# A change to a kernel

A Trainium2 kernel in raw Bass. Each change is traced through the code before it is run; then its result is given, and at the end why.

## The inputs

From the reference program:

~~~python
kernel_name = 'mk_gnn_resnorm_d2_gnn_r8_3acd85'
~~~

The reference program's inputs, by name, type and shape:

~~~text
x: float32 [12500, 32]
src: int32 [400000]
dst: int32 [400000]
edge_attr_32: float32 [400000, 32]
L0_gnn_W1: float32 [32, 32]
L0_gnn_att_s1: float32 [2, 16]
L0_gnn_att_d1: float32 [2, 16]
L0_gnn_b1: float32 [32]
L0_gnn_ea1: float32 [1]
L0_gnn_W2: float32 [32, 32]
L0_gnn_att_s2: float32 [2, 16]
L0_gnn_att_d2: float32 [2, 16]
L0_gnn_b2: float32 [32]
L0_gnn_W3: float32 [32, 32]
L0_gnn_att_s3: float32 [1, 32]
L0_gnn_att_d3: float32 [1, 32]
L0_gnn_b3: float32 [32]
L1_gnn_W1: float32 [96, 64]
L1_gnn_b1: float32 [64]
L1_gnn_W2: float32 [64, 32]
L1_gnn_b2: float32 [32]
~~~

## The kernel

This version passes the check below. Parts that the changes do not touch are left out, as marked.

~~~python
import concourse.bass as bass
from concourse import mybir
from contextlib import ExitStack
N_NODES, N_EDGES, F = 12500, 400000, 32
HID = 64
P = 128
NT = 98
NP = P * NT
NQ = 4
L = 512
SQ = 32
W = L // SQ
NB = 4
NI = 196 // NB
NC = 196
Q = NC * L
EP = NQ * Q
EL = EP + NP
ROW = F + 2
OW = F + 4
BIG = float(2 ** 126)
TU = 7
NU = NT // TU
# ... lines 24 to 27 left out
HALF = NC // 2
ROUND = float(3 * 2 ** 22)
def need(eng, sem, value):
    if isinstance(value, int) and value <= 0:
        return
    eng.wait_ge(sem, value)
def build(nc, I, out):
# ... lines 35 to 37 left out
    with ctx:
        ctx.enter_context(nc.allow_non_contiguous_dma(reason="small parameter and index loads"))
        def dram(name, shape, dt):
            return nc.dram_tensor(name, shape, dt, kind="Internal").ap()
        def sb(name, shape, dt=fp32):
            return ctx.enter_context(nc.sbuf_tensor(name, shape, dt))
        def sem(name):
            return ctx.enter_context(nc.semaphore(name))
        def view(t, offset, dims, parts=P, p0=0):
            row = 1
            for n in t.shape[1:]:
                row *= n
            return bass.AP(tensor=t, offset=offset + p0 * row, ap=[[row, parts]] + dims)
        dstp = I["dst"]
        rrow = dram("rrow", (EP, 1), bf16)
        startd = dram("startd", (NP + P,), fp32)
# ... lines 54 to 60 stand in the diff
        ones = sb("ones", [P, P])
        qsel = sb("qsel", [P, P], bf16)
        nid = sb("nid", [P, NT])
        x_nm = sb("x_nm", [P, NT, F])
        x1_nm = sb("x1_nm", [P, NT, F])
        idx_all = sb("idx_all", [P, NC + NB, W], i32)
        start_nm = sb("start_nm", [P, NT])
        end_nm = sb("end_nm", [P, NT])
        has_nm = sb("has_nm", [P, NT])
        hasb_nm = sb("hasb_nm", [P, NT])
        cross_nm = sb("cross_nm", [P, NT, 3])
        last_nm = sb("last_nm", [P, NT], i32)
        scat_nm = sb("scat_nm", [P, NT], i32)
        tmp_a = sb("tmp_a", [P, NT])
# ... lines 75 to 84 stand in the diff
        att_col = [sb(f"att_col{l}", [P, 1]) for l in range(3)]
        w_as = [sb(f"w_as{l}", [P, P]) for l in range(3)]
        same_head = [sb(f"same_head{h}", [P, P]) for h in (1, 2)]
        ad_sel = sb("ad_sel", [NQ, 2, P])
        w_node = [sb(f"w_node{l}", [P, 4, ROW]) for l in range(3)]
# ... lines 90 to 98 stand in the diff
        d0f = sb("d0f", [112, TU])
        rowbuf = sb("rowbuf", [P, 2, TU, L], i32)
        rowidx = sb("rowidx", [P, 2, TU], i32)
        nid_half = sb("nid_half", [P, NT])
        sign_sum = sb("sign_sum", [P, NT])
# ... lines 104 to 110 stand in the diff
        r_sb = [sb(f"r_sb{b}", [P, L]) for b in range(2)]
        adf = [sb(f"adf{b}", [P, L]) for b in range(2)]
        u_sb = sb("u_sb", [P, L])
        pc = sb("pc", [P, L])
        mb = [sb(f"mb{b}", [P, L + 1]) for b in range(2)]
        s_b = [sb(f"s_b{b}", [P, L]) for b in range(2)]
# ... lines 117 to 124 stand in the diff
        sidx = [sb(f"sidx{b}", [P, TU], i32) for b in range(2)]
        ng = [sb(f"ng{b}", [P, TU, OW]) for b in range(2)]
# ... lines 127 to 138 left out
        std = sb("std", [P, TU])
        xn = [sb(f"xn{b}", [P, TU, F]) for b in range(2)]
# ... lines 141 to 151 stand in the diff
            "cnta", "cntb", "pdiag", "pbc", "ready", "wpe", "ticks2", "tickl")}
        E = {n: sem("e_" + n) for n in (
            "ld0", "ld1", "pr", "rs", "pad", "tin", "adf", "pas", "u", "lm", "mbc", "mb", "mn", "dif", "exp",
# ... lines 155 to 161 stand in the diff
        def tick(eng, which):
            eng.sem_inc(S[which], 1)
        block = ctx.enter_context(nc.Block())
        def chunk_rows(rows, v):
            t = rows.rearrange("(v p j) w -> v p (j w)", p=P, j=W)
            return t[v, :, :] if isinstance(v, int) else t[bass.ds(v, 1), :, :].rearrange("v p k -> (v p) k")
        def chunk_tile(t, k):
            row = 1
            for n in t.shape[1:]:
                row *= n
            return bass.AP(tensor=t, offset=0, ap=[[row, P], [1, k]])
        def quarters(rows, v):
# ... lines 174 to 181 stand in the diff
            n_par = [0]
            def par(o, i):
                eng.dma_start(o, i).then_inc(S["par"], 16)
                n_par[0] += 1
            eng.dma_start(d0i[:, :], bass.AP(tensor=dstp.tensor, offset=LEAD, ap=[[TU * L, 112], [L, TU]])).then_inc(S["d0"], 16)
            for k in range(8):
                at = k * HALF * L
                eng.dma_start(dt_[:, k, :], bass.AP(tensor=dstp.tensor, offset=LEAD + at - 1, ap=[[L, HALF], [1, L + 1]]))\
                   .then_inc(S["tiles"], 16)
            eng.dma_start(headidx[:, :], bass.AP(tensor=dstp.tensor, offset=LEAD, ap=[[Q, NQ], [1, 1]])).then_inc(S["hd"], 16)
            eng.wait_ge(S["const"], 4)
            for l in range(3):
                par(w_in[l][:, :], I[f"L0_gnn_W{l + 1}"])
                par(bias[l][:, :], I[f"L0_gnn_b{l + 1}"].partition_broadcast(P))
                att_s, att_d = I[f"L0_gnn_att_s{l + 1}"], I[f"L0_gnn_att_d{l + 1}"]
                heads, ch = att_d.shape
                for q in range(NQ):
                    par(att_col[l][q * F:(q + 1) * F, :], att_s.rearrange("a (c b) -> (a c) b", b=1))
                for h in range(2):
                    o = w_att[l][h * ch:(h + 1) * ch, F + h:F + h + 1] if heads == 2 else w_att[l][:, F + h:F + h + 1]
# ... lines 202 to 218 stand in the diff
            eng.wait_ge(S["startw"], 32)
            eng.dma_start(end_nm[:, :], startd[1:NP + 1].rearrange("(p t) -> p t", t=NT)).then_inc(S["endr"], 16)
            eng.wait_ge(S["rw"], 1)
            for k in range(8):
                at = (k % 2) * HALF * NQ * L + (k // 2) * L
                eng.dma_start(bass.AP(tensor=rrow.tensor, offset=at, ap=[[NQ * L, HALF], [1, L]]), rbf[:, k, :]).then_inc(S["rw"], 16)
            def load_r(v, b, s):
                eng.dma_start(r_in[b][:, :], quarters(rrow, v)).then_inc(s, 16)
            def load_gat(layer, v, b):
# ... lines 228 to 230 left out
                eng.dma_start(ad[b][:, :, :].rearrange("q e h -> q (e h)"), quarters(aux[0:EP, :], v)).then_inc(E[f"ld{b}"], 16)
                load_r(v, b, E[f"ld{b}"])
            wide_v = auxx.rearrange("(p e) c -> p (e c)", p=P)
            def node(step):
                n0 = step * NU
                if step:
                    if step < 4:
                        src = bass.AP(tensor=state.tensor, offset=(EP - NQ * L + L - 1) * OW, ap=[[0, P], [L * OW, 3], [1, OW]])
                        for b in range(2):
                            eng.wait_ge(E[f"st{b}"], done_st(step - 1))
                        eng.dma_start(ends[:, :, :], src).then_inc(D["ends"], 16)
                    else:
                        src = bass.AP(tensor=vmax.tensor, offset=(EP - NQ * L + L - 1) * F, ap=[[0, P], [L * F, 3], [1, F]])
                        for b in range(2):
                            eng.wait_ge(M[f"st{b}"], done_st(0))
# ... lines 246 to 267 stand in the diff
                eng.wait_ge(D["head"], 16 * (step + 1))
                for b in range(2):
                    eng.wait_ge(D[f"s{b}"], (step + 1) * NU // 2 * TU * 16)
                if step < 3:
# ... lines 272 to 278 stand in the diff
                node(layer)
                if layer == 0:
# ... lines 281 to 283 left out
                def steps(v, b):
                    if not isinstance(v, int) or v + 2 < NC:
# ... lines 286 to 292 stand in the diff
                steps(1, 1)
                fill_x(0)
                with eng.Fori(1, NC // 2 - 1) as i:
                    steps(i * 2, 0)
                    steps(i * 2 + 1, 1)
                    fill_x(i)
# ... lines 299 to 309 stand in the diff
            load_mlp(0, 0)
            load_mlp(1, 1)
            load_mlp(2, 0)
            load_mlp(3, 1)
            with eng.Fori(1, NI - 1) as i:
                for k in range(NB):
                    load_mlp(i * NB + k, k % 2)
            for v in range(NC - NB, NC):
                load_mlp(v, v % 2)
            node(4)
            eng.wait_ge(D["xn"], 5 * NU)
# ... lines 321 to 326 left out
            eng.wait_ge(S["fill"], 64)
            eng.wait_ge(S["wide"], NC // 2 * 16)
            for b in range(2):
                eng.wait_ge(M[f"st{b}"], done_st(0))
                eng.wait_ge(D[f"tst{b}"], TST[4])
        @block.gpsimd
        def _(eng):
# ... lines 334 to 336 left out
            eng.memset(wide[:, :], -BIG).then_inc(S["const"], 1)
            eng.memset(tail_f[:, :], float(EP)).then_inc(S["const"], 1)
            eng.iota(nid[:, :], pattern=[[1, NT]], base=0, channel_multiplier=NT,
                     allow_small_or_imprecise_dtypes=True).then_inc(S["const"], 1)
# ... lines 341 to 347 stand in the diff
            eng.affine_select(out=ident[:, :], in_=ident[:, :], compare_op=ALU.not_equal, fill=1.0,
                              base=0, pattern=[[-1, P]], channel_multiplier=1).then_inc(S["blk"], 1)
            eng.affine_select(out=qsel[:, :].rearrange("p (q f) -> p q f", q=NQ),
                              in_=qsel[:, :].rearrange("p (q f) -> p q f", q=NQ), compare_op=ALU.not_equal, fill=1.0,
                              base=0, pattern=[[-1, NQ], [0, F]], channel_multiplier=1).then_inc(S["blk"], 1)
            for h in range(2):
                o = ad_sel[:, h, :].rearrange("k (q a i) -> k q a i", q=NQ, a=2)
                eng.affine_select(out=o, in_=o, compare_op=ALU.not_equal, fill=1.0, base=-2 * h,
# ... lines 356 to 363 left out
            def search(u, b):
# ... lines 365 to 367 left out
                for t in range(TU):
                    eng.indirect_dma_start(rowbuf[:, b, t, :], None, dst_rows,
                                           bass.IndirectOffsetOnAxis(ap=rowidx[:, b, t:t + 1], axis=0)).then_inc(S[f"row{b}"], 16)
# ... lines 371 to 375 left out
            def gather_nodes(step, u, b):
                n = (step - 1) * NU + u
                need(eng, D["gidx"], n + 1)
                need(eng, D["xn"], step * NU + u - 1)
                tick(eng, "tickp")
                src = state if step < 4 else vmax
                for t in range(TU):
                    eng.indirect_dma_start(ng[b][:, t, 0:(OW if step < 4 else F)], None, src[:, :],
                                           bass.IndirectOffsetOnAxis(ap=gidx[b][:, t:t + 1], axis=0)).then_inc(D[f"g{b}"], 16)
# ... lines 385 to 397 stand in the diff
                if step:
                    for b in range(2):
                        if step < 4:
                            eng.wait_ge(E[f"st{b}"], done_st(step - 1))
                        else:
                            eng.wait_ge(M[f"st{b}"], done_st(0))
                if step == 0:
                    eng.wait_ge(S["fill"], 64)
                if step == 3:
                    eng.wait_ge(S["wide"], NC // 2 * 16)
                if step == 4:
                    gather_nodes(step, 0, 0)
                    gather_nodes(step, 1, 1)
                    with eng.Fori(1, NU // 2) as i:
                        gather_nodes(step, i * 2, 0)
                        gather_nodes(step, i * 2 + 1, 1)
                    return
                if step:
                    gather_nodes(step, 0, 0)
                    with eng.Fori(0, NU // 2 - 1) as i:
                        gather_nodes(step, i * 2 + 1, 1)
                        scatter_nodes(step, i * 2, 0)
                        gather_nodes(step, i * 2 + 2, 0)
                        scatter_nodes(step, i * 2 + 1, 1)
                    gather_nodes(step, NU - 1, 1)
                    scatter_nodes(step, NU - 2, 0)
                    scatter_nodes(step, NU - 1, 1)
                else:
                    with eng.Fori(0, NU // 2) as i:
                        scatter_nodes(step, i * 2, 0)
                        scatter_nodes(step, i * 2 + 1, 1)
                for b in range(2):
# ... lines 430 to 450 stand in the diff
            node(3)
            gather_pass(3)
            node(4)
        def gathered(pass_, i):
            return i * (W // 2 * 16) + (pass_ * NI + 1) * (W // 2 * 16)
        @block.tensor
        def _(eng):
# ... lines 458 to 467 left out
            def node(step):
                def rows(u, b):
                    n = step * NU + u
                    need(eng, D["xn"], n + 1)
                    need(eng, D["xt"], n)
                    for k, t in enumerate((0, TU - 4)):
                        last = eng.transpose(p_t[:, k * P:(k + 1) * P],
                                             xn[b][:, t:t + 4, :].rearrange("p t f -> p (t f)"), ident[:, :])
                    last.then_inc(D["pt"], 1)
# ... lines 477 to 484 stand in the diff
                with eng.Fori(1, NU // 2) as i:
                    rows(i * 2, 0)
                    rows(i * 2 + 1, 1)
            def restart_row(b):
                return eng.matmul(p_r[b][:, :], qsel[0:NQ, :], r_in[b][:, :], start=True, stop=True)
            for layer in range(3):
                node(layer)
                def front(i, k):
                    v, b = i * NB + k, k % 2
                    n = v + layer * NC
                    need(eng, E[f"ld{b}"], (v - b) * 16 + (layer * NC * 16 + 32))
                    need(eng, E["mn"], n - 1)
                    tick(eng, "tickt")
                    restart_row(b).then_inc(E["pr"], 1)
                    need(eng, E["adf"], n)
                    for h in range(2):
                        last = eng.matmul(p_ad[:, :], ad_sel[:, h, :], view(ad[b], h, [[2, L]], parts=NQ), start=(h == 0), stop=(h == 1))
                    last.then_inc(E["pad"], 1)
                def source(i, k):
# ... lines 504 to 507 left out
                    eng.matmul(p_as[:, :], w_as[layer][:, :], h_sb[b][:, :], start=True, stop=True).then_inc(E["pas"], 1)
                front(0, 0)
                front(0, 1)
                source(0, 0)
                for k in range(2, NB):
                    front(0, k)
                    source(0, k - 1)
                with eng.Fori(1, NI) as i:
                    for k in range(NB):
# ... lines 517 to 553 stand in the diff
                return eng.activation(o, i, ACT.Copy)
            eng.dma_start(idx_all[:, :, :], I["src"]).then_inc(S["src"], 16)
            eng.wait_ge(S["samples"], 1)
            with eng.Fori(0, NU) as i:
                for t in range(TU):
                    one = lambda x: x[:, bass.ds(i * TU + t, 1)]
                    eng.activation(view(x1_nm, 2 * SAMPLES, [[1, SAMPLES]]), view(x1_nm, SAMPLES, [[1, SAMPLES]]), ACT.Sign,
                                   scale=-1.0, bias=one(nid_half), accum_out=one(sign_sum)).then_inc(S["sums"], 1)
                    eng.wait_ge(S["sums"], i * TU + (t + 1))
            eng.wait_ge(S["src"], 16)
            for k in range(NB):
                copy(idx[k][:, :], idx_all[:, k, :]).then_inc(S["aidx"], 1)
            eng.wait_ge(S["par"], N_PAR * 16)
            eng.activation(ea_s[:, 1:2], ea_s[:, 0:1], ACT.Tanh).then_inc(S["act0"], 1)
            def next_idx(v, k):
                src = idx_all[:, v + NB, :] if isinstance(v, int) else idx_all[:, bass.ds(v + NB, 1), :].rearrange("p c k -> p (c k)")
                copy(idx[k][:, :], src).then_inc(S["aidx"], 1)
            def node(step):
                def indices(u, b, which):
                    t, src = (gidx, last_nm) if which == "gidx" else (sidx, scat_nm)
# ... lines 574 to 580 left out
                def math(u, b):
                    n = step * NU + u
                    m = n - NU
                    if step in (1, 2, 3):
                        need(eng, D["dif"], m + 1)
# ... lines 586 to 588 left out
                        need(eng, D["zmin"], m + 1)
                        eng.activation(e_sb[:, :, :], z2[:, :, :], ACT.Exp).then_inc(D["zexp"], 1)
# ... lines 591 to 605 stand in the diff
                    math(u, b)
                if step == 0:
                    for u in range(2):
                        both(u, u)
                    with eng.Fori(1, NU // 2) as i:
# ... lines 611 to 628 left out
            for layer in range(3):
# ... lines 630 to 632 left out
                def restart(i, k):
# ... lines 634 to 637 left out
                    copy(r_sb[b][:, :], p_r[b][:, :]).then_inc(E["rs"], 1)
# ... lines 639 to 643 left out
                def exps(i, k):
                    n = i * NB + (layer * NC + k)
                    need(eng, E["dif"], n + 1)
                    eng.activation(xw[:, 0, :], xw[:, 0, :], ACT.Exp).then_inc(E["exp"], 1)
                    eng.activation(pc[:, :], xw[:, 1, :], ACT.Exp).then_inc(E["exp"], 1)
                def ends_out(i, k):
# ... lines 650 to 653 left out
                    copy(view(o_sb[b], F, [[2, 2], [OW, W], [1, 2]]), view(dm_t, 0, [[W * SQ, 2], [SQ, W], [16, 2]])).then_inc(E["dm"], 1)
# ... lines 655 to 657 left out
                    eng.dma_start(chunk_rows(state, v), chunk_tile(o_sb[b], W * OW)).then_inc(E[f"st{b}"], 16)
# ... lines 659 to 678 left out
            node(3)
            def rs(v, b):
# ... lines 681 to 690 stand in the diff
                eng.dma_start(chunk_rows(vmax, v), chunk_tile(o_sb[b], W * F)).then_inc(M[f"st{b}"], 16)
            def mlp(i, k, refill=True):
# ... lines 693 to 701 stand in the diff
            for k in range(NB):
                mlp(0, k)
            with eng.Fori(1, NI - 1) as i:
# ... lines 705 to 708 left out
            store(NC - 1, 1)
            node(4)
        @block.vector
        def _(eng):
# ... lines 713 to 730 left out
            for a in range(TU):
                last = v_.tensor_scalar(view(x1_nm, a * 112, [[1, 112]], parts=112), ident[0:112, 0:112], d0f[:, a:a + 1], None, ALU.mult)
            last.then_inc(S["pdiag"], 1)
# ... lines 734 to 737 left out
            def find_row(u, b, base):
# ... lines 739 to 741 left out
                v_.tensor_scalar(cnt_a[:, b, :], sums, 0.5, SAMPLES / 2 - 1, ALU.mult, ALU.add).then_inc(S["tickv"], 1)
# ... lines 743 to 745 left out
                v_.tensor_scalar(rowidx[:, b, :], cnt_a[:, b, :], float(LEAD // L), None, ALU.add).then_inc(S["cnta"], 1)
            def count_b(u, b, base):
                need(eng, S[f"row{b}"], (u - b) * (TU * 8) + TU * 16)
                tick(eng, "ticks2")
                for t in range(TU):
                    at = u * TU + t
# ... lines 752 to 756 left out
                v_.scalar_tensor_tensor(o, cnt_a[:, b, :], float(L), cnt_b[:, b, :], ALU.mult, ALU.add).then_inc(S["cntb"], 1)
                need(eng, S["cntb"], u + 1)
            def restarts(k, base):
# ... lines 760 to 762 left out
                v_.tensor_scalar(o, o, 2 * BIG, -BIG, ALU.mult, ALU.add).then_inc(S["tickv"], 1)
# ... lines 764 to 774 left out
            eng.wait_ge(S["par"], N_PAR * 16)
            for l in range(3):
# ... lines 777 to 779 left out
                last = v_.tensor_copy(w_att[l][:, 0:F], ident[0:F, 0:F])
            last.then_inc(S["wrep"], 1)
# ... lines 782 to 802 left out
            for q in range(NQ):
                last = v_.memset(rbf[0:1, 2 * q, 0:1], -BIG)
            last.then_inc(S["rw"], 1)
# ... lines 806 to 838 left out
            def node(step):
                n0 = step * NU
                K = CHAIN[step]
                base0 = nchain[0]
                def chunk(u, b):
# ... lines 844 to 849 left out
                    def part(t, w=None):
                        if w is None:
                            return t[:, u * TU:(u + 1) * TU] if isinstance(u, int) else t[:, bass.ds(u * TU, TU)]
                        return t[:, u * TU:(u + 1) * TU, :] if isinstance(u, int) else t[:, bass.ds(u * TU, TU), :]
                    n = n0 + u
                    if step:
                        need(eng, D[f"g{b}"], ((step - 1) * NU // 2) * TU * 16 + ((u - b) * (TU * 8) + TU * 16))
                        if isinstance(u, int) and u == 0:
                            eng.wait_ge(D["ends"], 16 * step)
                        tick(eng, "ticks2")
# ... lines 860 to 873 stand in the diff
                    G = ng[b]
                    def coef(i):
                        return view(k4, i * 2 * TU, [[2, TU], [1, 2], [0, 16]])
                    if step < 4:
                        lk(v_.tensor_copy(m4[:, 0, :, :], G[:, :, F + 2:OW]))
                        cr = part(cross_nm, 1)
                        cross_b = bass.AP(tensor=cr.tensor, offset=cr.offset, ap=[[NT * 3, P], [1, 3], [3, TU], [0, 2]])
                        lk(v_.tensor_tensor(m4[:, 1:4, :, :], cross_b, view(ends, F + 2, [[OW, 3], [0, TU], [1, 2]]), ALU.min))
                        lk(v_.tensor_reduce(nm[:, :, :].rearrange("p t h -> p (t h)"), view(m4, 0, [[1, 2 * TU], [2 * TU, 4]]), AX.X, ALU.max))
                        v_.tensor_tensor(m4[:, :, :, :].rearrange("p a t h -> p a (t h)"), m4[:, :, :, :].rearrange("p a t h -> p a (t h)"),
                                         view(nm, 0, [[0, 4], [1, 2 * TU]]), ALU.subtract).then_inc(D["dif"], 1)
# ... lines 885 to 904 left out
                    if step in (1, 2):
# ... lines 906 to 909 left out
                        v_.tensor_scalar(xn[b][:, :, :], z[:, :, :], -3.0, None, ALU.max).then_inc(D["xn"], 1)
# ... lines 911 to 928 left out
                    v_.tensor_scalar(row1[:, :], row1[:, :], 1.0 / F, LN_EPS, ALU.mult, ALU.add).then_inc(D["var"], 1)
                    need(eng, D["std"], (step - 3) * NU + u + 1)
                    lk(v_.reciprocal(row2[:, :], std[:, :]))
                    if step == 3:
                        lk(v_.tensor_tensor(xn[b][:, :, :], z[:, :, :], view(row2, 0, [[1, TU], [0, F]]), ALU.mult))
                        v_.tensor_copy(part(x1_nm, 1), xn[b][:, :, :]).then_inc(D["xn"], 1)
                    else:
                        v_.tensor_tensor(part(x1_nm, 1), z[:, :, :], view(row2, 0, [[1, TU], [0, F]]), ALU.mult).then_inc(D["xn"], 1)
# ... lines 937 to 944 left out
            for layer in range(3):
                node(layer)
# ... lines 947 to 949 left out
                def lead(i, k):
                    b = k % 2
# ... lines 952 to 958 stand in the diff
                    v_.tensor_tensor_scan(adf[b][:, :], r_sb[b][:, :], p_ad[:, :], adf[1 - b][:, L - 1:L], ALU.min, ALU.max).then_inc(E["adf"], 1)
                def logits(i, k):
                    b = k % 2
                    n = i * NB + (layer * NC + k)
                    need(eng, E["pas"], n + 1)
                    need(eng, E["adf"], n + 1)
                    v_.tensor_tensor(u_sb[:, :], adf[b][:, :], p_as[:, :], ALU.add).then_inc(E["u"], 1)
                    need(eng, E["u"], n + 1)
                    v_.scalar_tensor_tensor(xw[:, 0, :], u_sb[:, :], slope, u_sb[:, :], ALU.mult, ALU.max).then_inc(E["lm"], 1)
                    v_.tensor_copy(mb[b][:, 0:1], mb[1 - b][:, L:L + 1]).then_inc(E["mbc"], 1)
                    need(eng, E["lm"], n + 1)
                    need(eng, E["mbc"], n + 1)
                    v_.tensor_tensor_scan(mb[b][:, 1:L + 1], r_sb[b][:, :], xw[:, 0, :], mb[b][:, 0:1], ALU.min, ALU.max).then_inc(E["mb"], 1)
                    need(eng, E["mb"], n + 1)
                    v_.tensor_tensor(xw[:, 1, :], mb[b][:, 0:L], p_r[b][:, :], ALU.min).then_inc(E["mn"], 1)
                    need(eng, E["mn"], n + 1)
                    v_.tensor_tensor(xw[:, :, :], xw[:, :, :], view(mb[b], 1, [[0, 2], [1, L]]), ALU.subtract).then_inc(E["dif"], 1)
                def sums(i, k):
# ... lines 977 to 979 left out
                    v_.tensor_tensor_scan(d_b[b][:, :], pc[:, :], xw[:, 0, :], d_b[1 - b][:, L - 1:L], ALU.mult, ALU.add).then_inc(E["d"], 1)
                    need(eng, E["d"], n + 1)
                    v_.tensor_tensor(xw[:, 0, :], xw[:, 0, :], h_sb[b][:, :], ALU.mult).then_inc(E["ph"], 1)
                    need(eng, E["ph"], n + 1)
                    v_.tensor_tensor_scan(s_b[b][:, :], pc[:, :], xw[:, 0, :], s_b[1 - b][:, L - 1:L], ALU.mult, ALU.add).then_inc(E["s"], 1)
                    need(eng, E["dm"], n)
                    v_.transpose(dm_t[:, 0, :, :], view(d_b[b], 0, [[1, W], [W, SQ]])).then_inc(E["td"], 1)
                    v_.transpose(dm_t[:, 1, :, :], view(mb[b], 1, [[1, W], [W, SQ]])).then_inc(E["tm"], 1)
                    need(eng, E["s"], n + 1)
                    need(eng, E[f"st{b}"], (v - b) * 8 + layer * NC * 8)
                    v_.transpose(view(o_sb[b], 0, [[OW, W], [1, SQ]]), view(s_b[b], 0, [[1, W], [W, SQ]])).then_inc(E["ts"], 1)
# ... lines 991 to 1007 left out
            eng.wait_ge(E["ts"], 3 * NC)
            eng.wait_ge(E["tm"], 3 * NC)
# ... lines 1010 to 1031 stand in the diff
                need(eng, M[f"st{b}"], (v - b) * 8)
                v_.transpose(view(o_sb[b], 0, [[F, W], [1, SQ]]), view(s_b[b], 0, [[1, W], [W, SQ]])).then_inc(M["out"], 1)
            rows(0, 0)
            for k in range(NB):
                mlp(0, k)
            with eng.Fori(1, NI - 1) as i:
# ... lines 1038 to 1067 left out
~~~

## The check

Each version is built for the chip and then run in the instruction-level simulator with its race detector on. The run must end, and the outputs must be finite and agree with the reference within bounds. A version can fail by a data race, a semaphore race, a deadlock, NaN or inf, wrong values, a read of memory that it has not written, or a refusal by the build. The simulator fills memory that was never written with NaN and refuses most reads of bytes that still belong to an earlier tile. The race detector takes semaphore waits and drains, with what follows from them, as order. Queue order serves between TensorE's matmuls and transposes, except in the row-tile case below; on another engine it does not order a compute instruction's write after an earlier compute instruction's read, whatever the distance. It also counts as data races, when nothing orders them, two engines on one PSUM bank and 32-partition quadrant, reads included; two matmuls from different row tiles of one tiling mode into one bank and quadrant; and two Pool instructions in which different Q7 cores both read or both write the same 16 partitions, the cores being counted from each operand's start partition. A wait on an engine's compute instruction covers its earlier compute instructions. Most reads of SBUF or PSUM bytes last written under another tensor's name are refused, padding included.

## Change 1, to the kernel above

~~~diff
--- before.py
+++ after.py
@@ -54,7 +54,9 @@
         table = dram("table", (NP, F), fp32)
         adtable = dram("adtable", (NP, 2), fp32)
         aux = dram("aux", (EL, 2), fp32)
-        auxx = dram("auxx", (EL, F), fp32)
+        tablex = dram("tablex", (NP, HID), fp32)
+        adx = dram("adx", (NP, HID), fp32)
+        auxx = dram("auxx", (EL, HID), fp32)
         state = dram("state", (EP, OW), fp32)
         vmax = dram("vmax", (EP, F), fp32)
         ident = sb("ident", [P, P])
@@ -75,10 +77,10 @@
         tmp_b = sb("tmp_b", [P, NT])
         tmp_c = sb("tmp_c", [P, NT])
         tmp_d = sb("tmp_d", [P, NT])
-        wide = sb("wide", [P, 1617])
+        wide = sb("wide", [P, 2112])
         tail_f = sb("tail_f", [1, P])
         headidx = sb("headidx", [NQ, 1], i32)
-        headrow = sb("headrow", [NQ, ROW])
+        headrow = sb("headrow", [NQ, HID])
         w_in = [sb(f"w_in{l}", [F, F]) for l in range(3)]
         w_rep = [sb(f"w_rep{l}", [F, NQ, F]) for l in range(3)]
         w_att = [sb(f"w_att{l}", [F, ROW]) for l in range(3)]
@@ -90,9 +92,10 @@
         bias = [sb(f"bias{l}", [P, F]) for l in range(3)]
         bias2 = sb("bias_mlp", [P, F])
         ea_s = sb("ea_s", [P, 4])
-        w_hid = sb("w_hid", [P, 3, 2, P])
+        w_hid = sb("w_hid", [P, 2, P])
         w_out = sb("w_out", [P, 2, P])
-        b_hid = sb("b_hid", [P, 1])
+        w_x = sb("w_x", [P, 4, 2, HID])
+        b_hid = sb("b_hid", [P, 2])
         dt_ = sb("dt_", [HALF, 8, L + 1], i32)
         rbf = sb("rbf", [HALF, 8, L], bf16)
         d0i = sb("d0i", [112, TU], i32)
@@ -104,7 +107,7 @@
         cnt_a = sb("cnt_a", [P, 2, TU])
         cnt_b = sb("cnt_b", [P, 2, TU])
         idx = [sb(f"idx{k}", [P, W], i32) for k in range(NB)]
-        g = [sb(f"g{k}", [P, W, F]) for k in range(NB)]
+        g = [sb(f"g{k}", [P, W, HID]) for k in range(NB)]
         ad = [sb(f"ad{b}", [NQ, L, 2]) for b in range(2)]
         h_sb = [sb(f"h_sb{b}", [P, L]) for b in range(2)]
         r_in = [sb(f"r_in{b}", [NQ, L], bf16) for b in range(2)]
@@ -117,8 +120,10 @@
         d_b = [sb(f"d_b{b}", [P, L]) for b in range(2)]
         dm_t = sb("dm_t", [P, 2, W, SQ])
         o_sb = [sb(f"o_sb{b}", [P, W, OW]) for b in range(2)]
-        xd_in = [sb(f"xd_in{b}", [P, W, F]) for b in range(2)]
-        xs_t = [sb(f"xs_t{b}", [P, L]) for b in range(2)]
+        gx = g
+        xd_in = [sb(f"xd_in{b}", [P, W, HID]) for b in range(2)]
+        xds = [[adf[b], h_sb[b]] for b in range(2)]
+        pre = [pc, mb[0]]
         xe_t = [sb(f"xe_t{b}", [P, L]) for b in range(2)]
         hid = d_b
         gidx = [sb(f"gidx{b}", [P, TU], i32) for b in range(2)]
@@ -141,11 +146,14 @@
         xt = sb("xt", [P, 2, P])
         th = [sb(f"th{b}", [P, TU, F]) for b in range(2)]
         td = [sb(f"td{b}", [P, TU, 2]) for b in range(2)]
+        thx = [sb(f"thx{b}", [P, TU, HID]) for b in range(2)]
+        tdx = xd_in
         bank = [ctx.enter_context(nc.psum_tensor(f"bank{k}", [P, 512], fp32)) for k in range(6)]
         xw = ctx.enter_context(nc.psum_tensor("xw", [P, 2, 512], fp32))
         p_r, p_ad, p_as = bank[0:2], bank[2], bank[3]
-        p_hid, p_v, p_xd = (bank[4], bank[5]), bank[3], bank[2]
-        p_t, p_n = bank[0], bank[1]
+        p_hid, p_v = (bank[4], bank[5]), bank[3]
+        p_xd, p_xs = xw[:, 0, :], (bank[2][:, :], xw[:, 1, :])
+        p_t, p_n = bank[0], bank[1:3]
         S = {n: sem("q_" + n) for n in (
             "scat", "const", "par", "blk", "wide", "fill", "src", "tiles", "dve", "rw", "hd", "d0", "act0",
             "xload", "startw", "endr", "wrep", "wnode", "tickp", "tickv", "samples", "sums", "ticks", "tickt", "aidx", "row0", "row1",
@@ -155,7 +163,7 @@
             "d", "ph", "s", "ts", "td", "tm", "dm", "st0", "st1")}
         e_g = [[sem(f"e_g{k}{h}") for h in range(2)] for k in range(NB)]
         M = {n: sem("m_" + n) for n in (
-            "ld0", "ld1", "pr", "rs", "txd", "adf", "txs", "phid", "rel0", "rel1", "pv", "scan", "out", "st0", "st1")}
+            "ld0", "ld1", "pr", "rs", "txd", "xds", "pre", "txs", "z", "phid", "rel", "pv", "scan", "out", "st0", "st1")}
         D = {n: sem("n_" + n) for n in (
             "gidx", "sidx", "g0", "g1", "s0", "s1", "ends", "dif", "exp", "zmin", "zexp", "var", "std", "xn", "pt", "xt", "pn",
             "tb", "tst0", "tst1", "chain", "head", "headw", "out")}
@@ -174,8 +182,8 @@
             t = rows.rearrange("(v q l) w -> v q (l w)", q=NQ, l=L)
             return t[v, :, :] if isinstance(v, int) else t[bass.ds(v, 1), :, :].rearrange("v q k -> (v q) k")
         done_st = lambda layer: (layer + 1) * (NC // 2) * 16
-        N_PAR = 3 * 2 + 3 * 2 + 3 * 4 + 2 + 2 + 12 + 4
-        TST = [k * NU // 2 * 32 for k in range(4)] + [3 * NU // 2 * 32 + NU // 2 * 16]
+        N_PAR = 3 * 2 + 3 * 2 + 3 * 4 + 2 + 4 * 4
+        TST = [k * NU // 2 * 32 for k in range(5)]
         CHAIN = (0, 21, 19, 25, 17)
         @block.sync
         def _(eng):
@@ -202,17 +210,16 @@
                     par(o, att_d[h % heads:h % heads + 1, :].rearrange("a c -> c a"))
             par(bias2[:, :], I["L1_gnn_b2"].partition_broadcast(P))
             par(ea_s[:, 0:1], I["L0_gnn_ea1"].partition_broadcast(P))
-            for half in range(2):
-                par(b_hid[half * HID:(half + 1) * HID, :], I["L1_gnn_b1"].rearrange("(a b) -> a b", b=1))
-                for q in range(2):
-                    s = 2 * half + q
-                    for k in range(3):
-                        par(w_hid[s * F:(s + 1) * F, k, half, q * HID:(q + 1) * HID], I["L1_gnn_W1"][k * F:(k + 1) * F, :])
-                    par(w_out[q * HID:(q + 1) * HID, half, s * F:(s + 1) * F], I["L1_gnn_W2"])
+            for q in range(NQ):
+                at = slice(q * F, (q + 1) * F)
+                par(b_hid[at, :], I["L1_gnn_b1"].rearrange("(h k) -> k h", h=2))
+                par(w_hid[at, :, at], I["L1_gnn_W1"][2 * F:3 * F, :].rearrange("f (h k) -> f h k", h=2))
+                par(w_out[at, :, at], I["L1_gnn_W2"].rearrange("(h k) o -> k h o", h=2))
+                par(w_x[at, q, :, :], I["L1_gnn_W1"][0:2 * F, :].rearrange("(k f) o -> f k o", k=2))
             assert n_par[0] == N_PAR, n_par
             eng.dma_start(x_nm[:, :, :].rearrange("p t f -> p (t f)"), I["x"].rearrange("(p t) f -> p (t f)", t=NT)).then_inc(S["xload"], 16)
             for k in range(4):
-                eng.dma_start(aux[:, :].rearrange("(p e) c -> p (e c)", p=P)[:, k * 1617:(k + 1) * 1617], wide[:, :]).then_inc(S["fill"], 16)
+                eng.dma_start(aux[:, :].rearrange("(p e) c -> p (e c)", p=P)[:, k * 1617:(k + 1) * 1617], wide[:, 0:1617]).then_inc(S["fill"], 16)
             eng.wait_ge(S["ready"], 1)
             eng.dma_start(startd[0:NP].rearrange("(p t) -> p t", t=NT), start_nm[:, :]).then_inc(S["startw"], 16)
             eng.dma_start(startd[NP:].rearrange("(a b) -> a b", a=1), tail_f[:, :]).then_inc(S["startw"], 16)
@@ -246,22 +253,14 @@
                         eng.dma_start(ends[:, :, 0:F], src).then_inc(D["ends"], 16)
                 if step == 4:
                     return
-                tv = table.rearrange("(p t) c -> p (t c)", t=NT)
-                w = F * TU
+                w, w_d, h_tab, d_tab, h_src, d_src = (F, 2, table, adtable, th, td) if step < 3 else (HID, HID, tablex, adx, thx, tdx)
                 def store(u, b):
-                    if step < 3:
-                        need(eng, D["tb"], n0 + u + 1)
-                        tick(eng, "tickl")
-                        src = th[b][:, :, :].rearrange("p t c -> p (t c)")
-                        av = adtable.rearrange("(p t) c -> p (t c)", t=NT)
-                        eng.dma_start(av[:, u * (2 * TU):(u + 1) * (2 * TU)] if isinstance(u, int) else av[:, bass.ds(u * (2 * TU), 2 * TU)],
-                                      td[b][:, :, :].rearrange("p t c -> p (t c)")).then_inc(D[f"tst{b}"], 16)
-                    else:
-                        need(eng, D["xn"], n0 + u + 1)
-                        tick(eng, "tickl")
-                        src = xn[b][:, :, :].rearrange("p t c -> p (t c)")
-                    eng.dma_start(tv[:, u * w:(u + 1) * w] if isinstance(u, int) else tv[:, bass.ds(u * w, w)], src)\
-                       .then_inc(D[f"tst{b}"], 16)
+                    need(eng, D["tb"], n0 + u + 1)
+                    tick(eng, "tickl")
+                    for t, k, src in ((d_tab, w_d, d_src), (h_tab, w, h_src)):
+                        tv = t.rearrange("(p t) c -> p (t c)", t=NT)
+                        eng.dma_start(tv[:, u * (k * TU):(u + 1) * (k * TU)] if isinstance(u, int) else tv[:, bass.ds(u * (k * TU), k * TU)],
+                                      src[b][:, 0:TU, :].rearrange("p t c -> p (t c)")).then_inc(D[f"tst{b}"], 16)
                 with eng.Fori(0, NU // 2) as i:
                     store(i * 2, 0)
                     store(i * 2 + 1, 1)
@@ -272,7 +271,7 @@
                     eng.dma_start(bass.AP(tensor=aux.tensor, offset=0, ap=[[2 * L, NQ], [1, 2]]), headrow[:, 0:2])\
                        .then_inc(D["headw"], 16)
                 else:
-                    eng.dma_start(bass.AP(tensor=auxx.tensor, offset=0, ap=[[F * L, NQ], [1, F]]), headrow[:, 0:F])\
+                    eng.dma_start(bass.AP(tensor=auxx.tensor, offset=0, ap=[[HID * L, NQ], [1, HID]]), headrow[:, :])\
                        .then_inc(D["headw"], 16)
                 eng.wait_ge(D["headw"], 16 * (step + 1))
             for layer in range(3):
@@ -286,7 +285,7 @@
                         load_gat(layer, v + 2, b)
                 def fill_x(i):
                     if layer == 0:
-                        w = EL * F // P // (NC // 2)
+                        w = EL * HID // P // (NC // 2)
                         eng.dma_start(wide_v[:, i * w:(i + 1) * w] if isinstance(i, int) else wide_v[:, bass.ds(i * w, w)],
                                       wide[:, 0:w]).then_inc(S["wide"], 16)
                 steps(0, 0)
@@ -299,11 +298,10 @@
                 fill_x(NC // 2 - 1)
             node(3)
             def load_mlp(v, b):
-                need(eng, M["adf"], v - 1)
-                need(eng, M["phid"], v * 2 - 2)
+                need(eng, M["pre"], v * 2 - 2)
                 tick(eng, "tickl")
                 load_r(v, b, M[f"ld{b}"])
-                eng.dma_start(chunk_tile(xd_in[b], W * F), chunk_rows(auxx[0:EP, :], v)).then_inc(M[f"ld{b}"], 16)
+                eng.dma_start(chunk_tile(xd_in[b], W * HID), chunk_rows(auxx[0:EP, :], v)).then_inc(M[f"ld{b}"], 16)
                 e_ = I["edge_attr_32"]
                 eng.dma_start(xe_t[b][:, :], e_[v, :, :] if isinstance(v, int) else e_[bass.ds(v, 1), :, :].rearrange("v p l -> (v p) l"))\
                    .then_inc(M[f"ld{b}"], 16)
@@ -341,7 +339,7 @@
             eng.memset(same_head[1][:, :], 1.0)
             eng.memset(ad_sel[:, :, :], 0.0)
             eng.memset(same_head[0][:, :], 0.0).then_inc(S["blk"], 1)
-            for t in [w_hid, w_out] + w_att:
+            for t in [w_hid, w_out, w_x] + w_att:
                 eng.memset(t[tuple([slice(None)] * len(t.shape))], 0.0)
             eng.memset(headrow[:, :], 0.0).then_inc(S["const"], 1)
             eng.wait_ge(S["blk"], 3)
@@ -385,13 +383,10 @@
             def scatter_nodes(step, u, b):
                 n = step * NU + u
                 need(eng, D["sidx"], n + 1)
-                if step < 3:
-                    need(eng, D["tb"], n + 1)
-                else:
-                    need(eng, D["xn"], n + 1)
+                need(eng, D["tb"], n + 1)
                 tick(eng, "tickp")
                 for t in range(TU):
-                    o, i_ = (aux, td[b][:, t, :]) if step < 3 else (auxx, xn[b][:, t, :])
+                    o, i_ = (aux, td[b][:, t, :]) if step < 3 else (auxx, tdx[b][:, t, :])
                     eng.indirect_dma_start(o[:, :], bass.IndirectOffsetOnAxis(ap=sidx[b][:, t:t + 1], axis=0),
                                            i_, None).then_inc(D[f"s{b}"], 16)
             def node(step):
@@ -430,21 +425,22 @@
                     eng.wait_ge(D[f"tst{b}"], TST[step + 1])
                 if step == 0:
                     eng.wait_ge(S["hd"], 16)
-                t, w = (adtable, 2) if step < 3 else (table, F)
+                t, w = (adtable, 2) if step < 3 else (adx, HID)
                 if step:
                     eng.wait_ge(D["headw"], 16 * step)
                 eng.indirect_dma_start(headrow[:, 0:w], None, t[:, :],
                                        bass.IndirectOffsetOnAxis(ap=headidx[:, 0:1], axis=0)).then_inc(D["head"], 16)
-            def gather_edges(n, k):
+            def gather_edges(pass_, n, k):
                 need(eng, S["aidx"], n + 1)
                 tick(eng, "tickp")
                 for j in range(W):
-                    eng.indirect_dma_start(g[k][:, j, :], None, table[:, :],
+                    o, t = (g[k][:, j // 2, (j % 2) * F:(j % 2 + 1) * F], table) if pass_ < 3 else (gx[k][:, j, :], tablex)
+                    eng.indirect_dma_start(o, None, t[:, :],
                                            bass.IndirectOffsetOnAxis(ap=idx[k][:, j:j + 1], axis=0)).then_inc(e_g[k][j // (W // 2)], 16)
             def gather_pass(pass_):
                 with eng.Fori(0, NI) as i:
                     for k in range(NB):
-                        gather_edges(i * NB + (pass_ * NC + k), k)
+                        gather_edges(pass_, i * NB + (pass_ * NC + k), k)
             for layer in range(3):
                 node(layer)
                 gather_pass(layer)
@@ -477,8 +473,11 @@
                     need(eng, D["xt"], n + 1)
                     need(eng, D["tb"], n)
                     for k in range(2):
-                        last = eng.matmul(p_n[:, k * 4 * ROW:(k + 1) * 4 * ROW], xt[:, k, :],
-                                          w_node[step][:, :, :].rearrange("p t c -> p (t c)"), start=True, stop=True)
+                        if step < 3:
+                            o, w = p_n[k][:, 0:4 * ROW], w_node[step][:, :, :].rearrange("p t c -> p (t c)")
+                        else:
+                            o, w = p_n[k][:, :], w_x[:, :, :, :].rearrange("p t k c -> p (t k c)")
+                        last = eng.matmul(o, xt[:, k, :], w, start=True, stop=True)
                     last.then_inc(D["pn"], 1)
                 rows(0, 0)
                 rows(1, 1)
@@ -517,37 +516,29 @@
                         front(i, k)
                         source(i - (k == 0), (k - 1) % NB)
                 source(NI - 1, NB - 1)
-            eng.wait_ge(E["dif"], 3 * NC)
+            node(3)
             def front(v, b):
                 need(eng, M[f"ld{b}"], (v - b) * 24 + 48)
                 need(eng, M["rs"], v - 1)
                 tick(eng, "tickt")
                 restart_row(b).then_inc(M["pr"], 1)
-            def middle(v, b):
-                need(eng, M["adf"], v + 1)
-                need(eng, M["txs"], v + 1)
                 for h in range(2):
-                    need(eng, M[f"rel{h}"], v)
-                    for k, t in enumerate((xs_t[b][:, :], adf[b][:, :], xe_t[b][:, :])):
-                        last = eng.matmul(p_hid[h][:, :], w_hid[:, k, h, :], t, start=(k == 0), stop=(k == 2))
-                    last.then_inc(M["phid"], 1)
+                    need(eng, M["pre"], v * 2 + (h - 1))
+                    eng.matmul(p_hid[h][:, :], w_hid[:, h, :], xe_t[b][:, :], start=True, stop=True).then_inc(M["phid"], 1)
+            def back(v):
                 need(eng, M["scan"], v)
                 for h in range(2):
-                    need(eng, M[f"rel{h}"], v + 1)
+                    need(eng, M["rel"], v * 2 + (h + 1))
                     last = eng.matmul(p_v[:, :], w_out[:, h, :], hid[h][:, :], start=(h == 0), stop=(h == 1))
                 last.then_inc(M["pv"], 1)
             front(0, 0)
             front(1, 1)
-            middle(0, 0)
-            front(2, 0)
-            middle(1, 1)
-            with eng.Fori(1, NC // 2 - 1) as i:
+            back(0)
+            with eng.Fori(1, NC // 2) as i:
                 for b in range(2):
-                    front(i * 2 + (b + 1), 1 - b)
-                    middle(i * 2 + b, b)
-            front(NC - 1, 1)
-            middle(NC - 2, 0)
-            middle(NC - 1, 1)
+                    front(i * 2 + b, b)
+                    back(i * 2 + (b - 1))
+            back(NC - 1)
         @block.scalar
         def _(eng):
             def copy(o, i):
@@ -591,15 +582,16 @@
                     if step in (3, 4):
                         need(eng, D["var"], (step - 3) * NU + u + 1)
                         eng.activation(std[:, :], row1[:, :], ACT.Sqrt).then_inc(D["std"], 1)
-                    if step < 3:
+                    if step < 4:
                         need(eng, D["pt"], n + 1)
                         copy(xt[:, :, :], p_t[:, 0:2 * P].rearrange("p (a b) -> p a b", a=2)).then_inc(D["xt"], 1)
                         need(eng, D["pn"], n + 1)
-                        need(eng, D[f"tst{b}"], TST[step] + (u - b) * (16 if step < 3 else 8))
+                        need(eng, D[f"tst{b}"], TST[step] + (u - b) * 16)
                         need(eng, D[f"s{b}"], (step * NU // 2) * TU * 16 + (u - b) * (TU * 8))
-                        for t, a, w in ((th, 0, F), (td, F, 2)):
-                            copy(t[b][:, 0:4, :], view(p_n, a, [[ROW, 4], [1, w]]))
-                            last = copy(t[b][:, 4:TU, :], view(p_n, 5 * ROW + a, [[ROW, 3], [1, w]]))
+                        row = ROW if step < 3 else 2 * HID
+                        for t, a, w in ((th, 0, F), (td, F, 2)) if step < 3 else ((thx, 0, HID), (tdx, HID, HID)):
+                            copy(t[b][:, 0:4, :], view(p_n[0], a, [[row, 4], [1, w]]))
+                            last = copy(t[b][:, 4:TU, :], view(p_n[1], row + a, [[row, 3], [1, w]]))
                         last.then_inc(D["tb"], 1)
                 def both(u, b):
                     indices(u, b, "sidx")
@@ -681,10 +673,12 @@
                 need(eng, M["pr"], v + 1)
                 need(eng, M["scan"], v - 1)
                 copy(r_sb[b][:, :], p_r[b][:, :]).then_inc(M["rs"], 1)
-            def rel(v, b):
-                need(eng, M["phid"], v * 2 + 1)
-                need(eng, M["pv"], v)
-                eng.activation(hid[0][:, :], p_hid[0][:, :], ACT.Relu, bias=b_hid[:, 0:1]).then_inc(M["rel0"], 1)
+            def rel(v):
+                for h in range(2):
+                    need(eng, M["z"], v * 2 + (h + 1))
+                    if h == 0:
+                        need(eng, M["pv"], v)
+                    eng.activation(hid[h][:, :], p_xs[h], ACT.Relu, bias=b_hid[:, h:h + 1]).then_inc(M["rel"], 1)
             def store(v, b):
                 need(eng, M["out"], v + 1)
                 tick(eng, "ticks")
@@ -693,9 +687,10 @@
                 v, b = i * NB + k, k % 2
                 if not isinstance(v, int) or v + 1 < NC:
                     rs(v + 1, 1 - b)
-                rel(v, b)
                 if refill:
+                    need(eng, M["txs"], v * 2 + 2)
                     next_idx(v, k)
+                rel(v)
                 if not isinstance(v, int) or v > 0:
                     store(v - 1, 1 - b)
             rs(0, 0)
@@ -860,14 +855,8 @@
                     if step == 4:
                         need(eng, D["xn"], n)
                         tick(eng, "ticks2")
-                    if step < 3:
+                    if step < 4:
                         need(eng, D["pt"], n - 1)
-                    elif step == 3:
-                        need(eng, D[f"tst{b}"], TST[step] + (u - b) * (16 if step < 3 else 8))
-                        need(eng, D[f"s{b}"], (step * NU // 2) * TU * 16 + (u - b) * (TU * 8))
-                        if isinstance(u, int) and u < 2:
-                            need(eng, D["pt"], 3 * NU)
-                        tick(eng, "ticks2")
                     if step == 0:
                         v_.tensor_copy(xn[b][:, :, :], part(x_nm, 1)).then_inc(D["xn"], 1)
                         return 0
@@ -952,7 +941,7 @@
                     n = i * NB + (layer * NC + k)
                     for h in range(2):
                         eng.wait_ge(e_g[k][h], gathered(layer, i))
-                    v_.transpose(view(h_sb[b], 0, [[1, W], [W, SQ]]), g[k][:, :, :]).then_inc(E["tin"], 1)
+                    v_.transpose(view(h_sb[b], 0, [[1, W], [W, SQ]]), view(g[k], 0, [[F, W], [1, F]])).then_inc(E["tin"], 1)
                     need(eng, E["rs"], n + 1)
                     need(eng, E["pad"], n + 1)
                     need(eng, E["adf"], n)
@@ -1010,22 +999,33 @@
             node(3)
             def rows(v, b):
                 need(eng, M[f"ld{b}"], (v - b) * 24 + 48)
-                need(eng, M["adf"], v)
-                need(eng, M["phid"], v * 2 - 2)
-                v_.transpose(view(p_xd, 0, [[1, W], [W, SQ]]), xd_in[b][:, :, :]).then_inc(M["txd"], 1)
-                need(eng, M["rs"], v + 1)
-                need(eng, M["txd"], v + 1)
-                v_.tensor_tensor_scan(adf[b][:, :], r_sb[b][:, :], p_xd[:, :], adf[1 - b][:, L - 1:L], ALU.min, ALU.max).then_inc(M["adf"], 1)
+                for h in range(2):
+                    need(eng, M["xds"], v * 2 + h)
+                    v_.transpose(view(xw, 0, [[1, W], [W, SQ]]), xd_in[b][:, :, h * F:(h + 1) * F]).then_inc(M["txd"], 1)
+                    if h == 0:
+                        need(eng, M["rs"], v + 1)
+                        need(eng, M["pre"], v * 2)
+                    need(eng, M["txd"], v * 2 + (h + 1))
+                    v_.tensor_tensor_scan(xds[b][h][:, :], r_sb[b][:, :], p_xd, xds[1 - b][h][:, L - 1:L], ALU.min, ALU.max).then_inc(M["xds"], 1)
+                for h in range(2):
+                    need(eng, M["phid"], v * 2 + (h + 1))
+                    need(eng, M["xds"], v * 2 + (h + 1))
+                    need(eng, M["z"], v * 2 + (h - 1))
+                    v_.tensor_tensor(pre[h][:, 0:L], xds[b][h][:, :], p_hid[h][:, :], ALU.add).then_inc(M["pre"], 1)
             def mlp(i, k, more=True):
                 v, b = i * NB + k, k % 2
                 for h in range(2):
                     eng.wait_ge(e_g[k][h], gathered(3, i))
-                v_.transpose(view(xs_t[b], 0, [[1, W], [W, SQ]]), g[k][:, :, :]).then_inc(M["txs"], 1)
+                for h in range(2):
+                    need(eng, M["rel"], v * 2 + (h - 1))
+                    o = view(bank[2], 0, [[1, W], [W, SQ]]) if h == 0 else view(xw, L, [[1, W], [W, SQ]])
+                    v_.transpose(o, gx[k][:, :, h * F:(h + 1) * F]).then_inc(M["txs"], 1)
+                for h in range(2):
+                    need(eng, M["txs"], v * 2 + (h + 1))
+                    need(eng, M["pre"], v * 2 + (h + 1))
+                    v_.tensor_tensor(p_xs[h], pre[h][:, 0:L], p_xs[h], ALU.add).then_inc(M["z"], 1)
                 if more:
                     rows(v + 1, 1 - b)
-                need(eng, M["phid"], v * 2 + 2)
-                need(eng, M["pv"], v)
-                v_.tensor_scalar(hid[1][:, :], p_hid[1][:, :], b_hid[:, 0:1], 0.0, ALU.add, ALU.max).then_inc(M["rel1"], 1)
                 need(eng, M["pv"], v + 1)
                 v_.tensor_tensor_scan(s_b[b][:, :], r_sb[b][:, :], p_v[:, :], s_b[1 - b][:, L - 1:L], ALU.min, ALU.max).then_inc(M["scan"], 1)
                 need(eng, M["scan"], v + 1)
~~~

### Trace

1. Hunks in order.
- DRAM: adds `tablex`, `adx`; `auxx` 32 to 64 wide.
- SBUF: `wide` 2112, `headrow` 64, `w_hid` smaller, new `w_x`, `b_hid` two columns, `g` doubled, `xs_t` gone, `gx = g`, `xd_in` doubled; `xds` on `adf`/`h_sb`, `pre` on `pc`/`mb[0]`, `thx`, `tdx = xd_in`.
- PSUM: `p_n` = banks 1,2; `p_xd` = `xw` half 0; `p_xs` = bank 2 and `xw` half 1.
- Semaphores: `xds`, `pre`, `z`, `rel`; `N_PAR`, `TST` change.
- Sync: parameter loads, fills, `store`, head row, `load_mlp`.
- Pool: memset, scatter, head gather, edge gather.
- PE: node(3), `front`/`back`.
- ACT: projections at step 3, `rel`, `next_idx` moved.
- DVE: node waits, h_sb input view, `rows`, `mlp`.

2. Space. W = 16. Growth: `wide` 1980, `headrow` 120, `w_hid`+`w_x`+`b_hid` 4, `g` 8192, `xd_in` 4096, `xs_t` -4096, `thx` 3584: 13,880 bytes. Printed tensors now: through `tmp_d` 44,656; `wide` through `ad_sel` 59,800; through `b_hid` 66,064; `dt_`, `rbf`, d0 pair 90,728; `rowbuf` through `idx` 120,608; `g` 136,992; `ad` 145,184; `h_sb` through `d_b` 175,912; `dm_t`, `o_sb`, `xd_in`, `xe_t` 196,904; the rest 207,364. The limit is about 208 KiB, so about 5,500 remain for left-out lines 127 to 138 (`ends`, `m4`, `k4`, `z`, `z2`, `e_sb`, rows). Those with inferable shapes take about 3.6 KB. The total cannot be closed; this stays a risk.

3. Counts. `par`: 6+6+12+2 (`bias2`, `ea_s`)+16, matching `2 + 4 * 4`. EL = 401408+12544 = 413952; times 64/128/98 = 2112, exact. `aux` fill is 6468 = 4*1617. `w_x` is cleared before the `const` increment, and sync waits `S["const"], 4`.

4. Projection values. `xt` rows are (t f); `w_x[at, q]` is block diagonal, columns (t k o), 512 = one bank. Is the second half offset right? It holds t = 3..6; `row + a` skips t = 3, taking 4..6. For steps below 3 the same reading in `p_n[1]` replaces `5 * ROW`. Order k = 0 source, k = 1 destination matches the former `w_hid` order `xs_t`, `adf`.

5. Node(3) order. n = 42..55. DVE at n waits `pt` n-1, so transpose n-2, reader of the same `xn[b]`, is done. The removed `tst`/`s` waits guarded reads of `xn` by DMAs that no longer occur. PE waits `xt` n and `tb` n before overwriting `p_t` and `p_n`. ACT overwrites `xt` only after `pn` of the previous chunk.
`tst`: two DMAs per chunk, 32 per parity, so u = 2 waits 672+32. `s`: 21*112 + (u-b)*56. Both match `TST[3]` and the scatter counts. TST[4] = 896 closes the step.

6. Bank 2 is now both `p_n[1]` and `p_ad`. Can PE's `front(0,0)` write it while ACT still reads? It waits `E["ld0"]`; those loads are issued after sync's node(layer), which waits the head gather, itself after all `tst`, after `tb`. Ordered. The E["dif"] wait removed from PE is implied by `D["xn"]`, set by DVE after that layer.

7. `tdx = xd_in`. Does `load_mlp(0,0)` overwrite it while stores or scatters read? Sync node(3) waits `D["head"]` 64, which follows Pool's wait for 896, and waits all `s`. Closed.

8. Edge gathers. Pass below 3 writes offset (j//2)*64+(j%2)*32 = 32j, as `view(g[k], 0, [[F, W], [1, F]])` reads. Pass 3 fills all 1024 columns. Reuse: `next_idx` now waits `txs` v*2+2, both reads of `gx[k]` done; the gathers themselves completed before `txs`. The layer-side equivalent waits are partly left out, but their sequence is unchanged.

9. DVE `rows`. v = 0: `ld0` 48, transpose to bank 6, `txd` 1, `rs` 1, scan, `xds` 1; then h = 1 waits `xds` 1 before rewriting bank 6. v = 1: `xds` 2. Same-engine write after read: `xds[b]` was read by the add at v-2 (`pre` v*2 covers it) and as carry at v-1 (`xds` v*2 covers it). `pre[h]` was read by z(v-1,h), count 2v+h-1, exactly the wait. Initial carries `adf[1]`, `h_sb[1]` are finite and r = -BIG restarts. `h_sb` had PE readers, closed by `pas` in `logits`; `pc` and `mb[0]` readers by `s`, `tm`.

10. Operands. The add reads SBUF `xds` and PSUM `p_hid`; z reads SBUF `pre` and PSUM `p_xs`, writing fp32. Each has one PSUM input, as the Trainium skill's PSUM page demands. ACT's `rel` reads PSUM with a [P,1] bias.

11. Bank conflicts. Bank 2 and bank 7: transpose at v waits `rel` 2v+h-1, i.e. rel(v-1,h); z waits `txs`; `rel` waits `z`. `rows(v+1)` touches bank 6 while ACT may read bank 7: different banks. Banks 4,5: PE waits `pre` 2v+h-1, the previous reader. Bank 3: `back` waits `scan` v. `p_r`: `rs` v-1. Before v = 0, bank 2's ACT reads precede the pass 3 gathers through `tb`, `tst`.

12. `hid[h]`: ACT waits `pv` v before h = 0, covering both. Inputs: `load_mlp(v)` waits `pre` 2v-2, implying `phid`, `xds`, `rs` of v-2; `xe_t`, `xd_in`, `r_in` are free.

13. Deadlock. PE front(0), front(1); the latter's `phid` needs `pre` 1, 2 from rows(0), which needs only front(0) and rs(0). DVE mlp(0): z 1, 2, then rows(1) needs `rs` 2: ACT copies it first in mlp(0). ACT rel(0), PE back(0), `pv` 1, scan 1. Then front(2) needs `pre` 3, 4, set by rows(1); ACT rs(2) needs `scan` 1, set. Middle v = 100: rs(101) needs `scan` 100, from mlp(99); front(101) needs `pre` 201, 202 from rows(100), issued in mlp(99). End: the loop runs front 2..195, back 1..194, then back(195). No cycle.

14. MLP values. `w_hid[at, h, at]` takes hidden h*32+k; `xds[b][h]`, the gx halves, `b_hid[:, h]` and `w_out` use the same split. `auxx` heads at HID*L*q match chunk 0's quarter rows.

15. Weighing. Every printed order closes. The riskiest new access is bank 2/bank 7 reuse between DVE and ACT, closed by `need(eng, M["rel"], v * 2 + (h - 1))`. Remaining doubt is SBUF space in unseen lines; a refusal would come first if it occurs. The forecast is a pass.

Verdict before the run: it passes the check (chance of passing: 77 in 100).

### Result

The version passed the check. It also gave the right result on a Trainium2 chip.

## Why change 1 passed

A near version failed with a semaphore race:

~~~text
SemaphoreRace: Activation (I-4512) waits for semaphore $201 n_tst0 >= 688, which can be met by SP (I-453) (incremented it to 688) and also by SP (I-454) (incremented it to 704): on hardware the wait may pass after either.
~~~

From that version to this one:

~~~diff
--- before.py
+++ after.py
@@ -587,5 +587,5 @@
                         copy(xt[:, :, :], p_t[:, 0:2 * P].rearrange("p (a b) -> p a b", a=2)).then_inc(D["xt"], 1)
                         need(eng, D["pn"], n + 1)
-                        need(eng, D[f"tst{b}"], TST[step] + (u - b) * (16 if step < 3 else 8))
+                        need(eng, D[f"tst{b}"], TST[step] + (u - b) * 16)
                         need(eng, D[f"s{b}"], (step * NU // 2) * TU * 16 + (u - b) * (TU * 8))
                         row = ROW if step < 3 else 2 * HID
~~~

The easiest place to break was the reuse of `thx[b]` and `tdx[b]` at step 3. `store` now issues two DMAs per chunk on `D[f"tst{b}"]`, 32 per chunk, where the old step 3 issued one of 16. ACT must wait for both before overwriting the staging tiles. With NU = 14, `TST[3]` is 3·7·32 = 672, and chunk u = 2 on parity 0 waits 672 + 2·16 = 704 in `need(eng, D[f"tst{b}"], TST[step] + (u - b) * 16)`.

The near version kept `(16 if step < 3 else 8)`, so it waited 672 + 2·8 = 688. The message shows just that: ACT waits for 688 while I-453 raises `n_tst0` to 688 and I-454 to 704, the two stores of one chunk. The rule comes from the message (a wait that different increments can meet) and from the Trainium skill's DMA page: increments of two DMAs in flight can fill one count, so 688 proves neither finished.

At 704 nothing else is in flight: the next store on that parity needs `D["tb"]`, which ACT raises only after this wait. By the same DMA page, the near version could let ACT overwrite tiles still being read on a chip (not run).

The trace in hindsight. The forecast was right. Step 5 decided it: two DMAs per chunk, 32 per parity, a wait of 672+32 at u = 2, and 896 for `TST[4]`, all recounted and correct. It did not spell out that 688 would be met by either store. The byte sums of step 2 recount to 207,364, leaving about 5,500, but its 3.6 KB for left-out tensors was a guess; the result settles that they fit. Step 8 rested on left-out layer waits, also settled by the run for the simulator. The bank 2 and bank 7 reuse, named riskiest in step 15, is closed by the `M["rel"]`, `M["txs"]` and `M["z"]` waits; the near failure lay elsewhere, in the `tst` wait.

To carry over. When a change makes a chunk issue two DMAs on one semaphore instead of one, recount every wait on it, including per-step multipliers, and check that each target counts every DMA it must cover, and that any increment it does not count is ordered after the wait or after the increments it counts.
